# A change to a kernel

A Trainium2 kernel in Tile. Each change is traced through the code before it is run; then its result is given, and at the end why.

## The kernel

This version passes the check below.

~~~python
import math
from contextlib import ExitStack
import concourse.bass as bass
import concourse.tile as tile
from concourse import mybir
from concourse.bass import ts
from concourse.masks import make_identity
from concourse._compat import with_exitstack
F32 = mybir.dt.float32
I32 = mybir.dt.int32
AF = mybir.ActivationFunctionType
ALU = mybir.AluOpType
AX = mybir.AxisListType
@with_exitstack
def kernel_body(
    ctx: ExitStack,
    tc: tile.TileContext,
    x: bass.AP,
    wq: bass.AP,
    wk: bass.AP,
    vo: bass.AP,
    qweights: bass.AP,
    scales: bass.AP,
    biases: bass.AP,
    lora_a: bass.AP,
    lora_b: bass.AP,
    ln_gamma: bass.AP,
    ln_beta: bass.AP,
    out: bass.AP,
):
    nc = tc.nc
    B, T, D = x.shape
    H, R, _ = wq.shape
    NL = qweights.shape[0]
    NB = NL // 2
    NG = scales.shape[2]
    GROUP = D // NG
    LR = lora_a.shape[1]
    P = 128
    NC = T // P
    Q4 = P // 32
    EPS = 1e-5
    HP = H // 2
    SUP = 32.0
    assert 2 * R == P and H % 2 == 0
    assert D == P and T == NC * P == 512
    const = ctx.enter_context(tc.tile_pool(name="const", bufs=1))
    work = ctx.enter_context(tc.tile_pool(name="work", bufs=3))
    small = ctx.enter_context(tc.tile_pool(name="small", bufs=8))
    psum = ctx.enter_context(tc.tile_pool(name="psum", bufs=1, space=bass.MemoryType.PSUM))
    def bank(name, tag):
        return psum.tile([P, NC, P], F32, tag=tag, name=name, bufs=1)
    ident = const.tile([P, P], F32, name="ident")
    make_identity(nc, ident)
    mhalf = const.tile([P, NC], F32, name="mhalf")
    nc.gpsimd.memset(mhalf, -0.5)
    vecs = const.tile([P, D], F32, name="vecs")
    nc.gpsimd.memset(vecs, 0.0)
    dummy = const.tile([P, 4], F32, name="dummy")
    nc.gpsimd.memset(dummy, 0.0)
    xs = [const.tile([P, NC, D], F32, name=f"x{b}") for b in range(B)]
    def load_x(b):
        nc.sync.dma_start(out=xs[b], in_=x[b].rearrange("(p c) d -> p c d", c=NC))
    q_i = const.tile([P, NL, D], I32, name="q_i")
    qk_sb = work.tile([P, 2, HP, D], F32, tag="eT", name="qk_sb", bufs=2)
    q_sb, k_sb = qk_sb[:, 0, :, :], qk_sb[:, 1, :, :]
    sc = const.tile([P, NL, NG], F32, name="sc")
    la = const.tile([LR, NL, D], F32, name="la")
    lb = const.tile([P, NL, LR], F32, name="lb")
    bias_bc = const.tile([P, NB, D], F32, name="bias_bc")
    vo_sb = const.tile([P, H, D], F32, name="vo_sb")
    groups = [(0, 2), (2, NL)]
    def load_q(l0, l1):
        nc.scalar.dma_start(
            out=q_i[:, l0:l1, :], in_=qweights.rearrange("l o d -> o l d")[:, l0:l1, :]
        )
    load_x(0)
    nc.scalar.dma_start(out=sc, in_=scales.rearrange("l o g -> o l g"))
    load_q(*groups[0])
    nc.sync.dma_start(out=lb, in_=lora_b.rearrange("l o r -> o l r"))
    nc.sync.dma_start(out=la, in_=lora_a.rearrange("l r d -> r l d"))
    load_q(*groups[1])
    nc.sync.dma_start(out=vecs[0:NL, :], in_=biases)
    nc.sync.dma_start(out=vecs[NL : NL + NB, :], in_=ln_gamma)
    nc.sync.dma_start(out=vecs[NL + NB : NL + 2 * NB, :], in_=ln_beta)
    nc.sync.dma_start(out=q_sb, in_=wq.rearrange("(g two) r d -> (two r) g d", two=2))
    nc.sync.dma_start(out=k_sb, in_=wk.rearrange("(g two) r d -> (two r) g d", two=2))
    nc.scalar.dma_start(
        out=bias_bc,
        in_=biases.rearrange("(k two) d -> two k d", two=2)[0].partition_broadcast(P),
    )
    load_x(1)
    load_x(2)
    nc.sync.dma_start(out=vo_sb, in_=vo.rearrange("h d e -> d h e"))
    for b in range(3, B):
        load_x(b)
    tasks = []
    def at(t, fn, *args):
        tasks.append((t, len(tasks), fn, args))
    def run_tasks():
        for _, _, fn, args in sorted(tasks, key=lambda x: x[:2]):
            fn(*args)
        tasks.clear()
    block = nc.cur_bb.bb.instructions
    begin = len(block)
    def table(fn):
        nc.scalar.activation(dummy[:, 0:1], dummy[:, 1:2], fn)
    warm = {}
    def busy(n):
        for _ in range(n):
            nc.tensor.transpose(warm["p"], ident, ident)
    def idle_bank(tag):
        if tag == "scores":
            p = psum.tile([P, 2, T], F32, tag=tag, name=f"warm_{tag}", bufs=2)
            warm["p"] = p[:, 0, :P]
        else:
            warm["p"] = bank(f"warm_{tag}", tag)[:, 0, :]
    cols = const.tile([P, NL + 2 * NB], F32, name="cols")
    ncol = NL + 2 * NB
    beta_at = NL + NB
    def columns():
        pt = bank("pt_cols", "g1")
        nc.tensor.transpose(pt[:, 0, :ncol], vecs[:ncol, :], ident[:ncol, :ncol])
        nc.scalar.copy(cols, pt[:, 0, :ncol])
    w = const.tile([P, NL, NG, GROUP], F32, name="w")
    wf = w.rearrange("p l g k -> p l (g k)")
    lbT = const.tile([LR, NL, P], F32, name="lbT")
    wT = const.tile([P, NL, P], F32, name="wT")
    class Weights:
        def __init__(self, l0, l1):
            self.l0, self.l1, self.n = l0, l1, l1 - l0
        def dequantized(self):
            l = slice(self.l0, self.l1)
            nc.vector.tensor_scalar(wf[:, l, :], q_i[:, l, :], 1.0 / 7.5, -1.0, ALU.mult, ALU.add)
            nc.vector.tensor_tensor(
                w[:, l], w[:, l],
                sc[:, l, :].unsqueeze(3).to_broadcast([P, self.n, NG, GROUP]), ALU.mult,
            )
        def lora_turn(self):
            self.pt = pt = bank(f"pt_lb{self.l0}", "acc1")
            for l in range(self.n):
                nc.tensor.transpose(pt[:LR, l, :], lb[:, self.l0 + l, :], ident)
        def lora_keep(self):
            nc.vector.tensor_copy(lbT[:, self.l0 : self.l1, :], self.pt[:LR, : self.n, :])
        def lora(self):
            self.pl = bank(f"pl{self.l0}", "acc1")
            for l in range(self.n):
                nc.tensor.matmul(
                    self.pl[:, l, :], lhsT=lbT[:, self.l0 + l, :], rhs=la[:, self.l0 + l, :],
                    start=True, stop=True,
                )
        def add(self):
            l = slice(self.l0, self.l1)
            nc.vector.tensor_tensor(wf[:, l, :], wf[:, l, :], self.pl[:, : self.n, :], ALU.add)
        def turn(self):
            pt = bank(f"pt_w{self.l0}", "acc1")
            for l in range(self.n):
                nc.tensor.transpose(pt[:, l, :], wf[:, self.l0 + l, :], ident)
            nc.scalar.copy(wT[:, self.l0 : self.l1, :], pt[:, : self.n, :])
    qT_w = const.tile([P, HP, P], F32, name="qT_w")
    kT_w = const.tile([P, HP, P], F32, name="kT_w")
    def projection_weights(src, dst, g0, scale, nm, t, t_keep):
        def turn():
            pt = bank(f"pt_{nm}{g0}", "acc1")
            for j in range(NC):
                nc.tensor.transpose(pt[:, j, :], src[:, g0 + j, :], ident)
            at_keep.append(pt)
        at_keep = []
        at(t, turn)
        at(t_keep, lambda: nc.scalar.mul(dst[:, g0 : g0 + NC, :], at_keep[0], scale))
    def transposed(src, name, tag):
        n = src.shape[1]
        p = bank(name, tag)
        for c in range(n):
            nc.tensor.transpose(p[:, c, :], src[:, c, :], ident)
        return p[:, :n, :]
    class Norm:
        def __init__(self, src, name, tag):
            self.src, self.name, self.tag = src, name, tag
        def stats(self):
            n = self.n = self.src.shape[1]
            st = small.tile([P, NC, 6], F32, tag="st", name=f"st_{self.name}")
            self.mv = small.tile([P, NC, 2], F32, tag="mv", name=f"mv_{self.name}")
            for c in range(n):
                nc.vector.bn_stats(out=st[:, c, :], in_=self.src[:, c, :])
            for c in range(n):
                nc.vector.bn_aggr(out=self.mv[:, c, :], in_=st[:, c, :])
        def root(self):
            n = self.n
            self.rstd = rstd = small.tile([P, NC], F32, tag="rstd", name=f"rstd_{self.name}")
            nc.gpsimd.tensor_scalar(rstd[:, :n], self.mv[:, :n, 1], EPS, None, ALU.add)
            nc.gpsimd.tensor_tensor(rstd[:, :n], rstd[:, :n], mhalf[:, :n], ALU.pow)
        def scale(self):
            z = work.tile([P, NC, D], F32, tag="z", name=f"z_{self.name}")
            for c in range(self.n):
                nc.vector.tensor_scalar(
                    z[:, c, :], self.src[:, c, :], self.mv[:, c, 0:1],
                    self.rstd[:, c : c + 1],
                    ALU.subtract, ALU.mult,
                )
            self.z = z[:, : self.n, :]
        def turn(self):
            self.p = transposed(self.z, f"p_{self.name}", self.tag)
    hTs = {}
    class Block:
        def __init__(self, f, k, b, tag):
            self.k, self.b, self.tag, self.name = k, b, tag, f"{f}_{k}_{b}"
        def first(self):
            self.py = bank(f"py{self.name}", self.tag)
            for c in range(NC):
                nc.tensor.matmul(
                    self.py[:, c, :], lhsT=hTs[self.b][:, c, :], rhs=wT[:, 2 * self.k, :],
                    start=True, stop=True,
                )
        def biased(self):
            y = work.tile([P, NC, D], F32, tag="y", name=f"y{self.name}")
            nc.vector.tensor_tensor(
                y, self.py, bias_bc[:, self.k, :].unsqueeze(1).to_broadcast([P, NC, D]), ALU.add
            )
            self.norm = Norm(y, self.name, self.tag)
            self.norm.stats()
        def root(self):
            self.norm.root()
        def scale(self):
            self.norm.scale()
        def turn(self):
            self.norm.turn()
        def gelu(self):
            k = self.k
            self.aT = work.tile([P, NC, P], F32, tag="aT", name=f"aT{self.name}")
            nc.scalar.activation(
                self.aT, self.norm.p, AF.Gelu,
                bias=cols[:, beta_at + k : beta_at + k + 1],
                scale=cols[:, NL + k : NL + k + 1],
            )
        def second(self):
            self.po = bank(f"po{self.name}", self.tag)
            nc.tensor.matmul(
                self.po, lhsT=wT[:, 2 * self.k + 1, :], rhs=self.aT, start=True, stop=True
            )
        def add(self):
            i = 2 * self.k + 1
            nc.vector.scalar_tensor_tensor(
                hTs[self.b], self.po, cols[:, i : i + 1], hTs[self.b], ALU.add, ALU.add
            )
    def ffn_start(n, f, b):
        hTs[b] = work.tile([P, NC, P], F32, tag="hT", name=f"hT{f}_{b}", bufs=4)
        nc.scalar.copy(hTs[b], n.p)
    def ffn_add(f, b, tag):
        ph = transposed(hTs[b], f"ph{f}_{b}", tag)
        nc.vector.scalar_tensor_tensor(xs[b], ph, 0.5, xs[b], ALU.mult, ALU.add)
        if f == 1:
            store(b)
    class Part:
        def __init__(self, f, b, c0, c1, tag):
            self.b, self.c = b, slice(c0, c1)
            self.n, self.tag, self.name = c1 - c0, tag, f"{f}_{b}_{c0}"
        def norm(self, src, kind):
            self.nm = Norm(src, f"{kind}{self.name}", self.tag)
            self.nm.stats()
        def root(self):
            self.nm.root()
        def scale(self):
            self.nm.scale()
        def turn(self):
            self.nm.turn()
        def start(self):
            h = work.tile([P, NC, P], F32, tag="hT", name=f"hT{self.name}", bufs=4)
            self.hT = h[:, : self.n, :]
            nc.scalar.copy(self.hT, self.nm.p)
        def bias(self, k):
            h = psum.tile([P, 2, T], F32, tag="scores", name=f"py{k}_{self.name}", bufs=2)
            self.py = h[:, 0, : self.n * D].rearrange("p (c d) -> p c d", c=self.n)
            nc.tensor.matmul(
                self.py, lhsT=ident[:, 2 * k : 2 * k + 1].to_broadcast([P, P]),
                rhs=vecs.unsqueeze(1).to_broadcast([P, self.n, D]),
                start=True, stop=False,
            )
        def first(self, k):
            for c in range(self.n):
                nc.tensor.matmul(
                    self.py[:, c, :], lhsT=self.hT[:, c, :], rhs=wT[:, 2 * k, :],
                    start=False, stop=c == self.n - 1,
                )
        def block_norm(self, k):
            self.norm(self.py, f"b{k}_")
        def gelu(self, k):
            a = work.tile([P, NC, P], F32, tag="aT", name=f"aT{k}_{self.name}")
            self.aT = a[:, : self.n, :]
            nc.scalar.activation(
                self.aT, self.nm.p, AF.Gelu,
                bias=cols[:, beta_at + k : beta_at + k + 1],
                scale=cols[:, NL + k : NL + k + 1],
            )
        def second(self, k):
            self.po = bank(f"po{k}_{self.name}", self.tag)[:, : self.n, :]
            nc.tensor.matmul(
                self.po, lhsT=wT[:, 2 * k + 1, :], rhs=self.aT, start=True, stop=True
            )
        def add(self, k):
            i = 2 * k + 1
            nc.vector.scalar_tensor_tensor(
                self.hT, self.po, cols[:, i : i + 1], self.hT, ALU.add, ALU.add
            )
        def end(self):
            self.ph = transposed(self.hT, f"ph{self.name}", self.tag)
        def sum(self):
            x = xs[self.b][:, self.c, :]
            nc.vector.scalar_tensor_tensor(x, self.ph, 0.5, x, ALU.mult, ALU.add)
    def lay_parts(f, b, times, t_block, lag, idle, then):
        HB, LAG = 5.5, 2.55
        for i in range(2):
            m = Part(f, b, 2 * i, 2 * i + 2, f"g{i}")
            for t, fn in zip(times[i], (
                lambda m=m: (m.norm(xs[b][:, m.c, :], "n"), m.root()), m.scale, m.turn, m.start,
                lambda m=m: m.bias(0),
            )):
                at(t, fn)
            for k in range(NB):
                t = t_block + HB * k + (0, lag if k == 0 else LAG)[i]
                at(t, m.first, k)
                at(t + 0.6, m.block_norm, k)
                at(t + 1.3, m.root)
                at(t + 2.5, m.scale)
                at(t + 3.0, m.turn)
                at(t + 3.6, m.gelu, k)
                at(t + 4.25, m.second, k)
                if k + 1 < NB:
                    at(t + 4.3, m.bias, k + 1)
                at(t + 5.0, m.add, k)
                if i == 0:
                    for dt, n in ((0.6, 3), (2.0, 2), (3.4, idle[k]), (4.9, 2)):
                        at(t + dt, busy, n)
            t = t_block + HB * NB + LAG * i
            at(t, m.end)
            at(t + 0.4, m.sum)
            then(m, t)
    class Unit:
        def __init__(self, f, b):
            self.f, self.b, self.tag = f, b, f"g{f}"
            self.n = Norm(xs[b], f"n{f}_{b}", self.tag)
        def lay_start(self, times, tag=None):
            if tag:
                self.tag = self.n.tag = tag
            for at_n, (fn, *args) in zip(times, (
                (self.n.stats,), (self.n.root,), (self.n.scale,), (self.n.turn,),
                (ffn_start, self.n, self.f, self.b),
            )):
                at(at_n, fn, *args)
        def lay_block(self, k, t, i, first=None):
            m = Block(self.f, k, self.b, self.tag)
            u, d, r, z, p, g = first or (
                t + 24.5 + 0.8 * i, t + 25.4 + 1.5 * i, t + 27.0 + 1.5 * i, t + 29.5 + i,
                t + 31.3 + 0.4 * i, t + 31.9 + 0.05 * i,
            )
            at(u, m.first)
            at(d, m.biased)
            at(r, m.root)
            at(z, m.scale)
            at(p, m.turn)
            at(g, m.gelu)
            t += 0 if first else SUP
            at(t + 21.0 + 0.9 * i, m.second)
            at(t + 22.0 + 0.8 * i, m.add)
        def lay_end(self, t, i):
            at(t + 24.5 + 0.8 * i, ffn_add, self.f, self.b, self.tag)
    xTs, accs, part_of = {}, {}, {}
    def lay_attn_input(b, t):
        n = Norm(xs[b], f"an{b}", "g0")
        def keep():
            xTs[b] = work.tile([P, NC, P], F32, tag="xT", name=f"axT{b}", bufs=2)
            nc.scalar.copy(xTs[b], n.p)
        at(t - SUP + 29.9, n.stats)
        at(t - 0.5, n.root)
        at(t + 3.6, n.scale)
        at(t + 17.6, n.turn)
        at(t + 18.4, keep)
    T_SCORES = (0.2, 1.05, 5.35, 6.2, 10.5, 11.35, 15.65, 16.5)
    T_MAX = (1.15, 2.3, 6.3, 7.45, 11.45, 12.6, 16.6, 17.75)
    T_EXP = (2.4, 3.8, 7.6, 9.0, 12.7, 14.1, 17.9, 20.3)
    T_INV = (3.9, 5.3, 8.65, 10.3, 14.15, 15.4, 20.1, 21.8)
    T_POOL = (4.0, 5.4, 9.2, 10.4, 14.2, 15.5, 20.1, 21.8)
    T_ACT = (5.3, 5.9, 10.4, 11.0, 15.5, 16.1, 21.8, 22.4)
    T_TURN = (8.7, 10.4, 14.2, 15.5, 18.9, 20.2, 23.6, 28.4)
    class Pair:
        def __init__(self, n):
            self.n, self.b, self.g = n, n // HP, n % HP
            self.name = f"{self.b}_{self.g}"
            self.last = n == B * HP - 1
        def qk_tile(self):
            self.qk = work.tile([P, 2, T], F32, tag="qk", name=f"qk{self.name}", bufs=2)
        def project(self, i, tag):
            if i == 0:
                self.qk_tile()
            self.pg = bank(f"p{'qk'[i]}{self.name}", tag)
            nc.tensor.matmul(
                self.pg, lhsT=(qT_w, kT_w)[i][:, self.g, :], rhs=xTs[self.b],
                start=True, stop=True,
            )
            pg = self.pg
            return lambda: nc.scalar.copy(self.qk[:, i, :], pg.rearrange("p c q -> p (c q)"))
        def lay_project(self, i, tag, t, t_keep):
            done = []
            at(t, lambda: done.append(self.project(i, tag)))
            at(t_keep, lambda: done[0]())
        def project_both(self):
            self.qk_tile()
            self.pg = psum.tile([P, 2, T], F32, tag="scores", name=f"pqk{self.name}", bufs=2)
            for i in range(2):
                nc.tensor.matmul(
                    self.pg[:, i, :], lhsT=(qT_w, kT_w)[i][:, self.g, :], rhs=xTs[self.b],
                    start=True, stop=True,
                )
        def keep_both(self):
            nc.scalar.copy(self.qk, self.pg)
        def project_part(self, j, i, tag):
            pg = bank(f"p{'qk'[j]}{self.name}_{i}", tag)[:, :2, :]
            nc.tensor.matmul(
                pg, lhsT=(qT_w, kT_w)[j][:, self.g, :], rhs=xTs[self.b][:, 2 * i : 2 * i + 2, :],
                start=True, stop=True,
            )
            nc.scalar.copy(self.qk[:, j, ts(i, T // 2)], pg.rearrange("p c q -> p (c q)"))
        def v_tile(self):
            self.v = work.tile([P, NC, 2, D], F32, tag="v", name=f"v{self.name}", bufs=2)
        def value(self, p, c):
            nc.tensor.matmul(
                p, lhsT=xTs[self.b][:, c, :], rhs=vo_sb[:, 2 * self.g : 2 * self.g + 2, :],
                start=True, stop=True,
            )
        def values(self):
            self.v_tile()
            self.pv = psum.tile([P, NC, 2, D], F32, tag="scores", name=f"pv{self.name}", bufs=2)
            for c in range(NC):
                self.value(self.pv[:, c, :, :], c)
        def keep_values(self):
            nc.scalar.copy(self.v, self.pv)
        def lay_half_values(self, i, tag, t, t_keep):
            p = []
            def products():
                if i == 0:
                    self.v_tile()
                p.append(bank(f"pv{self.name}_{i}", tag))
                for c in range(2):
                    self.value(p[0][:, 2 * c : 2 * c + 2, :], 2 * i + c)
            at(t, products)
            at(t_keep, lambda: nc.scalar.copy(
                self.v[:, 2 * i : 2 * i + 2, :, :].rearrange("p c h d -> p (c h) d"), p[0]
            ))
        def scores(self, c):
            if c == 0:
                self.nm = small.tile([P, NC, 2], F32, tag="nm", name=f"nm{self.name}")
                self.den = small.tile([P, NC, 2], F32, tag="den", name=f"den{self.name}")
                self.rden = small.tile([P, NC, 2], F32, tag="rden", name=f"rden{self.name}")
                self.ps, self.e = {}, {}
            ps = psum.tile([P, 2, T], F32, tag="scores", name=f"ps{self.name}_{c}", bufs=2)
            for j in range(2):
                rows = slice(j * R, (j + 1) * R)
                nc.tensor.matmul(
                    ps[:, j, :], lhsT=self.qk[rows, 0, ts(c, P)], rhs=self.qk[rows, 1, :],
                    start=True, stop=True,
                )
            self.ps[c] = ps
        def maxima(self, c):
            nc.vector.tensor_reduce(self.nm[:, c, :], self.ps[c], AX.X, ALU.max, negate=True)
        def exps(self, c):
            e = work.tile([P, 2, T], F32, tag="e", name=f"e{self.name}_{c}", bufs=4)
            for j in range(2):
                nc.scalar.activation(
                    e[:, j, :], self.ps[c][:, j, :], AF.Exp,
                    bias=self.nm[:, c, j : j + 1], accum_out=self.den[:, c, j : j + 1],
                )
            self.e[c] = e
        def inverse(self, c):
            nc.vector.reciprocal(self.rden[:, c, :], self.den[:, c, :])
        def divide(self, c, j, engine):
            e, r = self.e[c][:, j, :], self.rden[:, c, j : j + 1]
            if engine == "pool":
                nc.gpsimd.tensor_scalar(e, e, r, None, ALU.mult)
            else:
                nc.scalar.activation(e, e, AF.Copy, scale=r)
        def turn(self, c):
            if c == 0:
                self.tr = work.tile(
                    [P, Q4, 2 * NC, NC, 32], F32, tag="tr", name=f"tr{self.name}", bufs=2
                )
            nc.vector.transpose(
                self.tr[:, :, :, c, :],
                self.e[c].rearrange("p h (k j r) -> p j (h k) r", j=Q4, r=32),
            )
        def exchange(self):
            self.eT = work.tile(
                [P, Q4, 2 * NC, P], F32, tag="eT", name=f"eT{self.name}", bufs=2
            )
            for s in range(Q4):
                for i in range(Q4):
                    j = (i + s) % Q4
                    queue = nc.scalar if self.last and i % 2 else nc.sync
                    queue.dma_start(
                        out=self.eT[32 * j : 32 * (j + 1), i, :, :].rearrange("p a q -> p (a q)"),
                        in_=self.tr[32 * i : 32 * (i + 1), j, :, :, :].rearrange(
                            "p a c r -> p (a c r)"
                        ),
                    )
        def attend(self, j, k, tiles):
            first = self.g == 0 and j == 0 and k == 0
            if first:
                accs[self.b] = [
                    psum.tile([P, T], F32, tag=f"acc{i}", name=f"acc{i}_{self.b}", bufs=1)
                    for i in range(2)
                ]
            end = self.g == HP - 1 and k == NC - 1
            for i in range(tiles):
                rows = slice(i * P // tiles, (i + 1) * P // tiles)
                nc.tensor.matmul(
                    accs[self.b][i], lhsT=self.v[rows, k, j, :],
                    rhs=self.eT[rows, :, j * NC + k, :], start=first,
                    stop=end and (j == 1 or i == 1)
                    or self.b == B - 1 and i == 1 and self.g == HP - 3 and j == 0 and k == NC - 1,
                )
    def by_chunks(p, n=NC):
        return p.rearrange("p (i c q) -> p i c q", i=Q4, q=32)
    def attn_add(b):
        oT = work.tile([P, NC, P], F32, tag="oT", name=f"oT{b}", bufs=2)
        a = work.tile([P, T], F32, tag="a", name=f"a{b}", bufs=1)
        nc.scalar.copy(a, accs[b][1])
        nc.vector.tensor_tensor(
            oT.rearrange("p c (i q) -> p i c q", q=32), by_chunks(accs[b][0]), by_chunks(a),
            ALU.add,
        )
        def turn():
            po = transposed(oT, f"pot{b}", "g1")
            nc.vector.tensor_tensor(xs[b], xs[b], po, ALU.add)
        return turn
    def lay_last_sum(b, t, times):
        for i in range(2):
            c = slice(2 * i, 2 * i + 2)
            oT = work.tile([P, NC, P], F32, tag="oT", name=f"oT{b}_{i}", bufs=2)[:, :2, :]
            p = []
            at(t, lambda i=i, c=c, oT=oT: (nc.scalar.copy if i else nc.vector.tensor_copy)(
                oT.rearrange("p c (i q) -> p i c q", q=32), by_chunks(accs[b][0])[:, :, c, :],
            ))
            at(t + times[i][0], lambda i=i, oT=oT, p=p: p.append(
                transposed(oT, f"pot{b}_{i}", f"g{i}")
            ))
            at(t + times[i][1], lambda c=c, p=p: nc.vector.tensor_tensor(
                xs[b][:, c, :], xs[b][:, c, :], p[0], ALU.add
            ))
    def lay_other_sum(b, t):
        a = work.tile([P, NC, P], F32, tag="oT", name=f"other{b}", bufs=2)
        at(t, lambda: nc.scalar.copy(
            a.rearrange("p c (i q) -> p i c q", q=32), by_chunks(accs[b][1])
        ))
        def add():
            p = transposed(a, f"pother{b}", "g0")
            nc.vector.tensor_tensor(xs[b], xs[b], p, ALU.add)
        at(t + 1.5, add)
    pairs = [Pair(n) for n in range(B * HP)]
    TURNS = B * HP // 2
    def lay_turn(s):
        t = s * SUP
        two = pairs[2 * s : 2 * s + 2]
        last = s == TURNS - 1
        for x in range(2 * NC):
            m, c = two[x // NC], x % NC
            early = last and x > NC + 1
            at(t + T_SCORES[x], m.scores, c)
            at(t + T_MAX[x], m.maxima, c)
            at(t + (T_EXP[x] if not early else 17.9 + 1.4 * (c - 2)), m.exps, c)
            at(t + (T_INV[x] if not early else 20.1 + 1.2 * (c - 2)), m.inverse, c)
            at(t + (T_POOL[x] if not early else 20.2 + 1.2 * (c - 2)), m.divide, c, 0, "pool")
            at(t + (T_ACT[x] if not early else 20.3 + 1.25 * (c - 2)), m.divide, c, 1, "act")
            at(t + (T_TURN[x] if not early else 21.5 + 1.3 * (c - 2)), m.turn, c)
        at(t + 16.4, two[0].exchange)
        at(t + (29.6 if not last else 22.9), two[1].exchange)
        if not last:
            late = 2.3 if s % (HP // 2) == HP // 2 - 1 else 0.0
            a, b = pairs[2 * s + 2], pairs[2 * s + 3]
            a.lay_project(0, "g0", t + 17.7 + late, t + 18.6 + late)
            a.lay_project(1, "g1", t + 18.5 + late, t + 19.5 + late * 0.7)
            at(t + 26.2, b.project_both)
            at(t + 27.9, b.keep_both)
        if s:
            at(t + (22.75 if not last else 22.0), two[0].values)
            at(t + (24.5 if not last else 23.7), two[0].keep_values)
        at(t + (27.95 if not last else 23.8), two[1].values)
        at(t + (29.7 if not last else 25.6), two[1].keep_values)
        if s:
            a, b = pairs[2 * s - 2], pairs[2 * s - 1]
            for m, j, u in ((a, 0, 1.9), (a, 1, 7.1), (b, 0, 12.2)):
                for k in range(NC):
                    at(t + u + 0.43 * k, m.attend, j, k, 2)
            early = s % (HP // 2) == 0 or last
            for k, u in enumerate((19.4, 19.8, 20.2, 20.6) if early else (19.4, 19.8, 30.0, 30.4)):
                at(t + u, b.attend, 1, k, 1)
        if s and s % (HP // 2) == 0:
            r = s // (HP // 2) - 1
            done = []
            at(t + 22.9, lambda: done.append(attn_add(r)))
            at(t + 25.3, lambda: done[0]())
    def store(b):
        nc.sync.dma_start(out=out[b].rearrange("(p c) d -> p c d", c=NC), in_=xs[b])
    T0 = -33.0
    at(T0 + 0.1, table, AF.Gelu)
    at(T0 + 1.4, idle_bank, "acc0")
    at(T0 + 1.5, busy, 18)
    at(T0 + 6.0, busy, 4)
    at(T0 + 9.65, columns)
    for (l0, l1), times in zip(groups, (
        (5.4, 5.5, 6.1, 6.55, 7.3, 7.8), (8.3, 9.0, 10.0, 11.4, 12.5, 12.65)
    )):
        m = Weights(l0, l1)
        for t, fn in zip(
            times, (m.dequantized, m.lora_turn, m.lora_keep, m.lora, m.add, m.turn)
        ):
            at(T0 + t, fn)
    for (t, t_keep), (src, dst, g0, scale, nm) in zip((
        (17.55, 18.0), (20.0, 20.4), (23.05, 23.4), (26.0, 26.1)
    ), (
        (q_sb, qT_w, 0, 1.0 / math.sqrt(D), "q"), (k_sb, kT_w, 0, 1.0, "k"),
        (q_sb, qT_w, NC, 1.0 / math.sqrt(D), "q"), (k_sb, kT_w, NC, 1.0, "k"),
    )):
        projection_weights(src, dst, g0, scale, nm, T0 + t, T0 + t_keep)
    def input_part(m, t):
        def keep():
            if m.c.start == 0:
                xTs[m.b] = work.tile([P, NC, P], F32, tag="xT", name=f"axT{m.b}", bufs=2)
            nc.scalar.copy(xTs[m.b][:, m.c, :], m.nm.p)
        at(t + 0.8, m.norm, xs[m.b][:, m.c, :], "an")
        at(t + 1.6, m.root)
        at(t + 2.9, m.scale)
        at(t + 3.6, m.turn)
        at(t + 4.1, keep)
    lay_parts(
        0, 0, [[T0 + t for t in times] for times in (
            (3.7, 6.4, 7.2, 7.6, 7.5), (4.3, 7.7, 8.2, 8.6, 9.6)
        )],
        T0 + 8.7, 2.55, (2, 2, 2), input_part,
    )
    at(T0 + 27.3, table, AF.Exp)
    for t in (26.6, 28.0, 29.9, 30.8):
        at(T0 + t, busy, 6)
    for t in (5.3, 10.4, 15.6, 16.4 + 15.5):
        at(t, busy, 8)
    pairs[0].qk_tile()
    for i in range(2):
        for j, tm, tag in zip((1, 0), ((-3.6, -3.5), (-1.1, 0.1))[i], ("acc1", f"g{i}")):
            at(tm, pairs[0].project_part, j, i, tag)
    pairs[1].lay_project(0, "g1", 2.4, 3.72)
    pairs[1].lay_project(1, "acc1", 3.2, 3.74)
    pairs[0].lay_half_values(0, "acc1", 9.5, 10.3)
    pairs[0].lay_half_values(1, "acc1", 13.0, 15.4)
    for s in range(TURNS):
        lay_turn(s)
    for b, times, first in (
        (1, (-3.3, -2.9, -1.6, 1.95, 3.7), (4.5, 4.9, 6.4, 8.6, 15.0, 17.65)),
        (2, (-1.5, -1.4, 3.5, 7.1, 8.9), (9.45, 11.1, 12.5, 15.6, 17.6, 17.66)),
    ):
        m = Unit(0, b)
        m.lay_start(times, f"g{b - 1}")
        m.lay_block(0, 0.0, b - 1, first)
        for k in (1, 2):
            m.lay_block(k, (k - 1) * SUP, b - 1)
        m.lay_end(2 * SUP, b - 1)
    Q = HP // 2
    for b in range(B):
        t = b * Q * SUP
        if b:
            lay_attn_input(b, t - SUP)
        if b > 2:
            u = t - 5 * SUP
            m = Unit(0, b)
            m.lay_start((u - 2.0, u - 1.9, u + 3.7, u + 17.65, u + 18.9))
            for k in range(NB):
                m.lay_block(k, u + k * SUP, 0)
            m.lay_end(u + 3 * SUP, 0)
        if b < B - 1:
            u = t + (Q + 1) * SUP
            m = Unit(1, b)
            m.lay_start((u - 2.1, u - 1.8, u + 4.7, u + 17.5, u + 18.8))
            for k in range(NB):
                m.lay_block(k, u + k * SUP, 1)
            m.lay_end(u + 3 * SUP, 1)
    t = TURNS * SUP
    a, b = pairs[-2:]
    for i in range(2 * NC):
        at(t + 10.0 + 0.43 * i, a.attend, i // NC, i % NC, 1)
        at(t + 26.0 + 0.43 * i, b.attend, i // NC, i % NC, 1)
    lay_other_sum(B - 1, t + 14.0)
    E = t + 30.0
    def store_part(m, t):
        at(t + 0.8, lambda: nc.sync.dma_start(
            out=out[m.b].rearrange("(p c) d -> p c d", c=NC)[:, m.c, :], in_=xs[m.b][:, m.c, :]
        ))
    at(t + 25.8, idle_bank, "scores")
    at(t + 25.9, busy, 12)
    lay_last_sum(B - 1, E, ((0.9, 1.4), (1.0, 2.4)))
    lay_parts(
        1, B - 1, [[E + t for t in times] for times in (
            (1.8, 3.7, 4.2, 4.6, 1.5), (2.8, 4.8, 5.3, 5.7, 1.6)
        )],
        E + 5.0, 1.4, (6, 6, 6), store_part,
    )
    at(E + 1.65, idle_bank, "acc1")
    at(E + 1.7, busy, 18)
    run_tasks()
    end = len(block)
    before = {}
    for i in list(block)[begin:end]:
        if i.engine in before:
            tc.add_manual_dep(
                i, before[i.engine],
                mybir.DependencyInfo(mybir.DependencyClass.NoSync, mybir.DependencyReason.DATA),
                reason="order of the tasks",
            )
        before[i.engine] = i.name
_INS = [
    "L0_attn_x",
    "L0_attn_Q",
    "L0_attn_K",
    "L0_attn_VO",
    "L0_ffn_qweights",
    "L0_ffn_scales",
    "L0_ffn_biases",
    "L0_ffn_lora_a",
    "L0_ffn_lora_b",
    "L0_ffn_ln_gamma",
    "L0_ffn_ln_beta",
]
def kernel(**inputs):
    import numpy as _np
    import concourse.bacc as _bacc
    import concourse.tile as _tile
    from concourse import mybir as _mybir
    from concourse.bass_utils import run_bass_kernel_spmd as _run
    nc = _bacc.Bacc("TRN2", target_bir_lowering=False, num_devices=1)
    arrays, args = {}, []
    for name in _INS:
        a = _np.ascontiguousarray(inputs[name])
        arrays[f"in_{name}_dram"] = a
        args.append(
            nc.dram_tensor(
                f"in_{name}_dram", a.shape, _mybir.dt.from_np(a.dtype), kind="ExternalInput"
            ).ap()
        )
    shape = inputs["L0_attn_x"].shape
    args.append(nc.dram_tensor("out_0_dram", shape, F32, kind="ExternalOutput").ap())
    with _tile.TileContext(nc) as tc:
        kernel_body(tc, *args)
    r = _run(nc, [arrays], core_ids=[0])
    return r.results[0]["out_0_dram"]
~~~

## The check

Each version is built for the chip and then run in the instruction-level simulator with its race detector on. The run must end, and the outputs must be finite and agree with the reference within bounds. A version can fail by a data race, a semaphore race, a deadlock, NaN or inf, wrong values, a read of memory that it has not written, or a refusal by the build. The simulator fills memory that was never written with NaN and refuses most reads of bytes that still belong to an earlier tile. Tile gives a tile its slot at its first write; tiles of one tag take their slots in the order in which the code first writes them, while other ready work may be reordered; a deadlock over slots is found when the kernel is built.

## Change 1, to the kernel above

~~~diff
--- before.py
+++ after.py
@@ -335,6 +335,8 @@
             at(t, m.end)
             at(t + 0.4, m.sum)
             then(m, t)
+    exp_again = set()
+    TURNS = B * HP // 2
     class Unit:
         def __init__(self, f, b):
             self.f, self.b, self.tag = f, b, f"g{f}"
@@ -347,41 +349,48 @@
                 (ffn_start, self.n, self.f, self.b),
             )):
                 at(at_n, fn, *args)
-        def lay_block(self, k, t, i, first=None):
-            m = Block(self.f, k, self.b, self.tag)
-            u, d, r, z, p, g = first or (
-                t + 24.5 + 0.8 * i, t + 25.4 + 1.5 * i, t + 27.0 + 1.5 * i, t + 29.5 + i,
-                t + 31.3 + 0.4 * i, t + 31.9 + 0.05 * i,
-            )
-            at(u, m.first)
-            at(d, m.biased)
-            at(r, m.root)
-            at(z, m.scale)
-            at(p, m.turn)
-            at(g, m.gelu)
-            t += 0 if first else SUP
-            at(t + 21.0 + 0.9 * i, m.second)
-            at(t + 22.0 + 0.8 * i, m.add)
-        def lay_end(self, t, i):
-            at(t + 24.5 + 0.8 * i, ffn_add, self.f, self.b, self.tag)
+        def lay_blocks(self, s, i, first=None, kinds=range(4)):
+            for k in range(NB):
+                m = Block(self.f, k, self.b, self.tag)
+                u, d, r, z = first if first and k == 0 else (s * SUP + x for x in T_FIRST[kinds[s % 4]][i])
+                at(u, m.first)
+                at(d, m.biased)
+                at(r, m.root)
+                at(z, m.scale)
+                s += 1
+                t = s * SUP
+                p, g, o, a, e = (11.0, 11.2, 14.5, 14.6, 15.9) if s == TURNS else (
+                    17.65 + 0.1 * i, 22.0 + 0.1 * i, 25.4 + 0.8 * i, 26.3 + 0.8 * i, 31.4
+                )
+                at(t + p, m.turn)
+                at(t + g, m.gelu)
+                exp_again.add(t + 22.3)
+                at(t + o, m.second)
+                at(t + a, m.add)
+            at(t + e, ffn_add, self.f, self.b, self.tag)
     xTs, accs, part_of = {}, {}, {}
     def lay_attn_input(b, t):
         n = Norm(xs[b], f"an{b}", "g0")
         def keep():
             xTs[b] = work.tile([P, NC, P], F32, tag="xT", name=f"axT{b}", bufs=2)
             nc.scalar.copy(xTs[b], n.p)
-        at(t - SUP + 29.9, n.stats)
-        at(t - 0.5, n.root)
-        at(t + 3.6, n.scale)
-        at(t + 17.6, n.turn)
-        at(t + 18.4, keep)
+        at(t - SUP + 32.1, n.stats)
+        at(t + 1.0, n.root)
+        at(t + 4.7, n.scale)
+        at(t + 17.65, n.turn)
+        at(t + 17.8, keep)
     T_SCORES = (0.2, 1.05, 5.35, 6.2, 10.5, 11.35, 15.65, 16.5)
     T_MAX = (1.15, 2.3, 6.3, 7.45, 11.45, 12.6, 16.6, 17.75)
-    T_EXP = (2.4, 3.8, 7.6, 9.0, 12.7, 14.1, 17.9, 20.3)
-    T_INV = (3.9, 5.3, 8.65, 10.3, 14.15, 15.4, 20.1, 21.8)
-    T_POOL = (4.0, 5.4, 9.2, 10.4, 14.2, 15.5, 20.1, 21.8)
-    T_ACT = (5.3, 5.9, 10.4, 11.0, 15.5, 16.1, 21.8, 22.4)
-    T_TURN = (8.7, 10.4, 14.2, 15.5, 18.9, 20.2, 23.6, 28.4)
+    T_EXP = (2.4, 3.8, 7.6, 9.0, 12.7, 14.1, 17.9, 19.3)
+    T_INV = (3.9, 5.3, 8.65, 10.3, 14.15, 15.4, 20.1, 20.6)
+    T_POOL = (4.0, 5.4, 9.2, 10.4, 14.2, 15.5, 20.15, 20.65)
+    T_ACT = (5.3, 5.9, 10.4, 11.0, 15.5, 16.1, 20.7, 21.3)
+    T_TURN = (8.7, 10.4, 14.2, 15.5, 18.9, 20.5, 21.9, 23.2)
+    T_EARLY, T_LATE = (28.8, 29.7, 32.3, 35.6), (31.4, 32.0, 33.8, 36.0)
+    T_FIRST = (
+        (T_EARLY, None), (T_EARLY, (24.2, 25.0, 26.8, 35.5)), (None, T_EARLY),
+        ((25.5, 26.5, 28.5, 35.5), T_EARLY), (T_EARLY, T_LATE),
+    )
     class Pair:
         def __init__(self, n):
             self.n, self.b, self.g = n, n // HP, n % HP
@@ -519,16 +528,17 @@
                 )
     def by_chunks(p, n=NC):
         return p.rearrange("p (i c q) -> p i c q", i=Q4, q=32)
-    def attn_add(b):
+    def attn_copy(b, a):
+        a.append(work.tile([P, T], F32, tag="a", name=f"a{b}", bufs=1))
+        nc.scalar.copy(a[0], accs[b][1])
+    def attn_add(b, a):
         oT = work.tile([P, NC, P], F32, tag="oT", name=f"oT{b}", bufs=2)
-        a = work.tile([P, T], F32, tag="a", name=f"a{b}", bufs=1)
-        nc.scalar.copy(a, accs[b][1])
         nc.vector.tensor_tensor(
-            oT.rearrange("p c (i q) -> p i c q", q=32), by_chunks(accs[b][0]), by_chunks(a),
+            oT.rearrange("p c (i q) -> p i c q", q=32), by_chunks(accs[b][0]), by_chunks(a[0]),
             ALU.add,
         )
         def turn():
-            po = transposed(oT, f"pot{b}", "g1")
+            po = transposed(oT, f"pot{b}", "acc1")
             nc.vector.tensor_tensor(xs[b], xs[b], po, ALU.add)
         return turn
     def lay_last_sum(b, t, times):
@@ -555,7 +565,6 @@
             nc.vector.tensor_tensor(xs[b], xs[b], p, ALU.add)
         at(t + 1.5, add)
     pairs = [Pair(n) for n in range(B * HP)]
-    TURNS = B * HP // 2
     def lay_turn(s):
         t = s * SUP
         two = pairs[2 * s : 2 * s + 2]
@@ -571,32 +580,30 @@
             at(t + (T_ACT[x] if not early else 20.3 + 1.25 * (c - 2)), m.divide, c, 1, "act")
             at(t + (T_TURN[x] if not early else 21.5 + 1.3 * (c - 2)), m.turn, c)
         at(t + 16.4, two[0].exchange)
-        at(t + (29.6 if not last else 22.9), two[1].exchange)
+        at(t + (24.5 if not last else 22.9), two[1].exchange)
         if not last:
-            late = 2.3 if s % (HP // 2) == HP // 2 - 1 else 0.0
             a, b = pairs[2 * s + 2], pairs[2 * s + 3]
-            a.lay_project(0, "g0", t + 17.7 + late, t + 18.6 + late)
-            a.lay_project(1, "g1", t + 18.5 + late, t + 19.5 + late * 0.7)
-            at(t + 26.2, b.project_both)
-            at(t + 27.9, b.keep_both)
+            for m, u in ((a, 21.9), (b, 27.0)):
+                at(t + u, m.project_both)
+                at(t + u + 1.7, m.keep_both)
         if s:
-            at(t + (22.75 if not last else 22.0), two[0].values)
-            at(t + (24.5 if not last else 23.7), two[0].keep_values)
-        at(t + (27.95 if not last else 23.8), two[1].values)
-        at(t + (29.7 if not last else 25.6), two[1].keep_values)
+            at(t + (23.6 if not last else 22.0), two[0].values)
+            at(t + (25.3 if not last else 23.7), two[0].keep_values)
+        at(t + (29.7 if not last else 23.8), two[1].values)
+        at(t + (31.4 if not last else 25.6), two[1].keep_values)
         if s:
             a, b = pairs[2 * s - 2], pairs[2 * s - 1]
             for m, j, u in ((a, 0, 1.9), (a, 1, 7.1), (b, 0, 12.2)):
                 for k in range(NC):
                     at(t + u + 0.43 * k, m.attend, j, k, 2)
-            early = s % (HP // 2) == 0 or last
-            for k, u in enumerate((19.4, 19.8, 20.2, 20.6) if early else (19.4, 19.8, 30.0, 30.4)):
-                at(t + u, b.attend, 1, k, 1)
+            for k in range(NC):
+                at(t + 18.5 + 0.43 * k, b.attend, 1, k, 1)
         if s and s % (HP // 2) == 0:
             r = s // (HP // 2) - 1
-            done = []
-            at(t + 22.9, lambda: done.append(attn_add(r)))
-            at(t + 25.3, lambda: done[0]())
+            done, a = [], []
+            at(t + 17.85, attn_copy, r, a)
+            at(t + 24.4, lambda: done.append(attn_add(r, a)))
+            at(t + 26.9, lambda: done[0]())
     def store(b):
         nc.sync.dma_start(out=out[b].rearrange("(p c) d -> p c d", c=NC), in_=xs[b])
     T0 = -33.0
@@ -652,34 +659,30 @@
     for s in range(TURNS):
         lay_turn(s)
     for b, times, first in (
-        (1, (-3.3, -2.9, -1.6, 1.95, 3.7), (4.5, 4.9, 6.4, 8.6, 15.0, 17.65)),
-        (2, (-1.5, -1.4, 3.5, 7.1, 8.9), (9.45, 11.1, 12.5, 15.6, 17.6, 17.66)),
+        (1, (-3.3, -2.9, -1.6, 1.95, 3.7), (4.5, 4.9, 6.4, 8.6)),
+        (2, (-1.5, -1.4, 3.5, 7.1, 8.9), (9.45, 11.1, 12.5, 15.6)),
     ):
         m = Unit(0, b)
         m.lay_start(times, f"g{b - 1}")
-        m.lay_block(0, 0.0, b - 1, first)
-        for k in (1, 2):
-            m.lay_block(k, (k - 1) * SUP, b - 1)
-        m.lay_end(2 * SUP, b - 1)
+        m.lay_blocks(-1, b - 1, first, (4,) * 4)
     Q = HP // 2
     for b in range(B):
-        t = b * Q * SUP
         if b:
-            lay_attn_input(b, t - SUP)
+            lay_attn_input(b, (b * Q - 1) * SUP)
         if b > 2:
-            u = t - 5 * SUP
+            s = (b - 1) * Q - 1
+            t = s * SUP
             m = Unit(0, b)
-            m.lay_start((u - 2.0, u - 1.9, u + 3.7, u + 17.65, u + 18.9))
-            for k in range(NB):
-                m.lay_block(k, u + k * SUP, 0)
-            m.lay_end(u + 3 * SUP, 0)
+            m.lay_start((t + 0.1, t + 1.1, t + 5.8, t + 24.0, t + 24.7))
+            m.lay_blocks(s, 0)
         if b < B - 1:
-            u = t + (Q + 1) * SUP
+            s = (b + 1) * Q + 1
+            t = s * SUP
             m = Unit(1, b)
-            m.lay_start((u - 2.1, u - 1.8, u + 4.7, u + 17.5, u + 18.8))
-            for k in range(NB):
-                m.lay_block(k, u + k * SUP, 1)
-            m.lay_end(u + 3 * SUP, 1)
+            m.lay_start((t + 0.1, t + 1.1, t + 4.7, t + 17.65, t + 17.85))
+            m.lay_blocks(s, 1)
+    for t in sorted(x for x in exp_again if x < (TURNS - 1) * SUP):
+        at(t, table, AF.Exp)
     t = TURNS * SUP
     a, b = pairs[-2:]
     for i in range(2 * NC):
~~~

### Trace

**1. Hunks in order.**
- `exp_again = set()` is added and `TURNS` moves up. `HP` and `B` already exist there.
- `lay_blocks` replaces `lay_block` and `lay_end`. It touches PSUM tags g0 and g1 and the work tags y, z, aT and hT, with new times.
- `lay_attn_input` gets new times (g0, z, xT).
- The `T_*` tables change for x=5, 6 and 7. `T_EARLY`, `T_LATE` and `T_FIRST` are new.
- `attn_copy` is split from `attn_add` (tag "a"). `pot{b}` moves from g1 to acc1.
- In `lay_turn`, `two[1].exchange` goes to 24.5, both projections go through "scores", the values move, and the last four attends sit at 18.5 onward.
- The unit start times change, and `table` calls for Exp are added.

Sizes: `projection_weights` covers g0=0 and g0=NC=4, so HP=8 and Q=4. `idle` has three entries, so NB=3 and NL=6. B is not printed.

**2. What can go wrong.** `run_tasks` sorts by time, then insertion, and traces. The closing loop chains each engine's instructions in that order. A tile written in traced order before the slot it needs is given up would therefore deadlock where what frees the slot stands behind that write or behind work that needs it. The test is: at each first write, live tiles of that tag must be fewer than `bufs`.

**3. Names and unpacking.** Does `u, d, r, z = first if ... else (generator)` work? `first` now has four numbers, and every non-None table row has four. Can None be hit?
- f=0, b>2: s=(b-1)Q-1, so s%4 = 3, 0, 1 with i=0. Those rows are (25.5…), T_EARLY, T_EARLY. None at row 2 is not reached.
- f=1: s=(b+1)Q+1, so s%4 = 1, 2, 3 with i=1: (24.2…), T_EARLY, T_EARLY. None at row 0 is not reached.
- b=1,2: kinds (4,)*4, row 4, i=0 or 1. s=-1 uses `first`.

`e` comes from the last trip. In `lay_turn`, `done, a = [], []` rebinds `a` after bound methods have taken the pairs, and each call has its own cell, so the lambda sees the list. These close.

**4. Tag scores, 2 slots.** Middle turn, as (write, last read): 0.2–2.4, 1.05–3.8, 5.35–7.6, 6.2–9.0, 10.5–12.7, 11.35–14.1, 15.65–17.9, 16.5–19.3, project a 21.9–23.6, values 23.6–25.3, project b 27.0–28.7, values 29.7–31.4. The 23.6 tie can leave at most two live, which fits. The next turn starts at 32.2. Last turn: 22.0–23.7 and 23.8–25.6. No third tile appears.

**5. Tag g0.** Turn 0: part keep at -3.7, `project_part` -3.5, unit(0,1) 1.95–3.7, first 4.5–4.9, turn 17.65–22.0, second 25.4–26.3, next first 28.8–29.7, then 49.65. The last trip's `ffn_add` is 64+31.4=95.4. `lay_attn_input(1, 96)` has stats at 96.1, after that sum, and uses g0 at 17.65–17.8 of turn 3. Turn 7: attention input 17.65–17.8, unit(0,3) 24.0–24.7, first 25.5–26.5. Unit(0,3) ends at 10·32+31.4, and its attention input starts at 11·32+0.1. All disjoint and in data order.

**6. Tag g1.** `pairs[1]` 2.4–3.72, unit(0,2) 7.1–8.9, 9.45–11.1, 17.75–22.1, 26.2–27.1, T_LATE 31.4–32.0. It ends at 95.4. Unit(1,0) starts in turn 5: 17.65–17.85, 24.2–25.0; turn 6: 17.75–22.1, 26.2–27.1, 28.8–29.7; its sum is in turn 8 at 31.4. Unit(1,1) begins in turn 9. For b=B-2 the third block lands at s==TURNS: 11.0–11.2, 14.5–14.6, 15.9. The tail uses g1 only from E+1.0, which is 31.0. Disjoint.

**7. acc0 and acc1.** Is `attn_copy` at 17.85 too early, with attends running to 18.5+1.29=19.79? Those attends are `b.attend, 1, k, 1`: tiles=1 writes only `accs[b][0]`. acc1's last write is j=0, k=3, i=1 at 13.49, and there `end and (j == 1 or i == 1)` sets stop. So the copy reads a finished group. `attn_add` at 24.4 reads acc0 after 19.79. `pot{b}` writes acc1 at 26.9, after its only reader at 17.85, and is read in the same task. The next batch opens acc1 at 33.9 of that turn's clock. The Trainium skill makes a PSUM bank shared by two engines at once an error; Tile orders same-bank use inside a tile, and the slot release orders these successive tiles. In turn 0, `busy` at 31.9 still writes the acc0 warm tile, before acc0 opens at 33.9.

**8. Tag z, 3 slots.** z now lives from about 3.6 to 17.65, so this is the tightest. Turn 7: unit(1,0) 3.6–17.75, attention input 4.7–17.65, unit(0,3) start 5.8–24.0: three live at 5.8. Is a fourth present? Unit f=0 for the previous b ended in the turn with s%4=2, and the next f=0 block z is at 35.5. Three fits exactly. Turn 8 has two and turn 9 two. Turn 0: -1.6–1.95, 3.5–7.1, 8.6–17.65, 15.6–17.75: two at most.

**9. Other work tags.**
- y: 29.7–35.6, two live of 3. aT: 22.0–25.4, two. hT: two units of 4. mv and rstd: a few of 8.
- eT: `two[0].exchange` at 16.4 meets only the previous `two[1]` (read to 19.79), so two. `two[1]` at 24.5 comes after it.
- tr: turns 18.9, 20.5, 21.9, 23.2 precede 24.5. In the last turn 22.8 precedes 22.9.
- e, 4 slots: at 14.1, x2, x3, x4 and x5 make four; x2 leaves at 14.2. At 19.3, x5, x6 and x7 make three.
- v is written at 25.3 and 31.4, and earlier v's are read by 19.79. qk is written at 23.6 and 28.7, after scores end at 16.5. "a" is 17.85–24.4.
- xT: written at 17.8 of turn bQ-1, read by `project_both` at 21.9, two live.

**10. Producer before consumer.** x7: exp 19.3, inverse 20.6, pool 20.65, act 21.3, turn 23.2. x6: 17.9, 20.1, 20.15, 20.7, 21.9. Block: stats, root, scale, turn ascend in every row. `attn_add` at turn 4, 26.9 updates `xs[0]` before unit(1,0) stats in turn 5 at 0.1.

**11. Added table calls.** They write `dummy[:, 0:1]` from `dummy[:, 1:2]`, which was memset. On ScalarE they stand between gelu and later exps and only change the active table; the build places needed loads itself.

**12. Weighing.** No fault was met. The riskiest new access is the acc1 reuse with the early `attn_copy`, closed by the tiles=1 attends and the stop at i==1. The next is z at exactly three, closed by the turn counts in step 8. The forecast is a pass.

Verdict before the run: it passes the check (chance of passing: 90 in 100).

### Result

The version passed the check.

## Why change 1 passed

A near version deadlocked:

~~~text
DeadlockException: Deadlock detected!
Tile ph1_6_8556 (needed by I-8557, InstMatmult from kernel.py::175) is waiting for a slot of tag 'g1' of pool 'psum' (bufs=1); all of that tag's slots are held by pot7_1_8553.
If the tiles on a line above must be live at the same time, raise bufs= for their tag or give some of them another tag.
  line 748, in kernel: with _tile.TileContext(nc) as tc:
~~~

From that version to this one:

~~~diff
--- before.py
+++ after.py
@@ -337,4 +337,5 @@
             then(m, t)
     exp_again = set()
+    TURNS = B * HP // 2
     class Unit:
         def __init__(self, f, b):
@@ -359,10 +360,13 @@
                 s += 1
                 t = s * SUP
-                at(t + 17.65 + 0.1 * i, m.turn)
-                at(t + 22.0 + 0.1 * i, m.gelu)
+                p, g, o, a, e = (11.0, 11.2, 14.5, 14.6, 15.9) if s == TURNS else (
+                    17.65 + 0.1 * i, 22.0 + 0.1 * i, 25.4 + 0.8 * i, 26.3 + 0.8 * i, 31.4
+                )
+                at(t + p, m.turn)
+                at(t + g, m.gelu)
                 exp_again.add(t + 22.3)
-                at(t + 25.4 + 0.8 * i, m.second)
-                at(t + 26.3 + 0.8 * i, m.add)
-            at(t + T_END[i], ffn_add, self.f, self.b, self.tag)
+                at(t + o, m.second)
+                at(t + a, m.add)
+            at(t + e, ffn_add, self.f, self.b, self.tag)
     xTs, accs, part_of = {}, {}, {}
     def lay_attn_input(b, t):
@@ -388,5 +392,4 @@
         ((25.5, 26.5, 28.5, 35.5), T_EARLY), (T_EARLY, T_LATE),
     )
-    T_END = (31.4, 31.4)
     class Pair:
         def __init__(self, n):
@@ -563,5 +566,4 @@
         at(t + 1.5, add)
     pairs = [Pair(n) for n in range(B * HP)]
-    TURNS = B * HP // 2
     def lay_turn(s):
         t = s * SUP
@@ -680,5 +682,5 @@
             m.lay_start((t + 0.1, t + 1.1, t + 4.7, t + 17.65, t + 17.85))
             m.lay_blocks(s, 1)
-    for t in sorted(exp_again):
+    for t in sorted(x for x in exp_again if x < (TURNS - 1) * SUP):
         at(t, table, AF.Exp)
     t = TURNS * SUP
~~~

The tightest place is g1, one slot, at the tail. For b=B-2 the unit starts at s=(B-1)·4+1, and its third block finishes at s=B·4=TURNS. The last sum writes `pot{b}_1` to g1 at E+1.0=31.0 after TURNS·SUP and reads it at E+2.4=32.4.

The near version kept the steady times there: `at(t + T_END[i], ffn_add, ...)` with 31.4 put `ph1_6` on g1 between that write and that read. The message shows it: `ph1_6` waits for g1, held by `pot7_1`. The closing loop chains each engine in task order, so the VectorE add that frees `pot7_1` stands behind the VectorE sum that needs `ph1_6`; the message names only the two tiles, and this order in the code closes the cycle.

This version gives `(11.0, 11.2, 14.5, 14.6, 15.9) if s == TURNS`, so `ph1_6` is written and read at 15.9, before `pot7_1` at 31.0. `TURNS` also moves up, but this is not needed: `lay_blocks` reads it only when called, after the old place of the assignment.

The rule, that a tile cannot take a slot whose release follows it in the forced order, comes from the code and the message. The build found the cycle, so nothing reached a chip.

The trace in hindsight. The forecast was right. Step 6 decided it: it placed the third block of b=B-2 at s==TURNS, recounted as (B-1)·4+1+3=B·4, listed 11.0–11.2, 14.5–14.6 and 15.9, and put the tail's own use of g1 at 31.0. Step 12 ranked acc1 and z as the riskiest and not the g1 tail, which is where the near version broke. The pass settles the exact fit of z at three in step 8, at the build, and the early `attn_copy` in step 7, in the simulator; the chip is not run.

To carry over. When steady per-turn times are moved in a kernel with forced engine order, work out where the last unit's blocks land in the tail, and check each one-slot PSUM tag there between the other tile's first write and last read.
